# A change to a kernel

A Trainium2 kernel in raw Bass. Each change is traced through the code before it is run; then its result is given, and at the end why.

## The inputs

From the reference program:

~~~python
kernel_name = 'mk_gnn_ffn_d1_gnn_r8_8d9202'
~~~

The reference program's inputs, by name, type and shape:

~~~text
x: float32 [6250, 256]
src: int32 [206250]
dst: int32 [206250]
L0_gnn_W: float32 [256, 256]
L0_gnn_b: float32 [256]
L0_gnn_prelu_a: float32 [256]
L0_ffn_Wr: float32 [256, 8]
L0_ffn_br: float32 [8]
L0_ffn_W1: float32 [8, 256, 512]
L0_ffn_b1: float32 [8, 512]
L0_ffn_W2: float32 [8, 512, 256]
L0_ffn_b2: float32 [8, 256]
L0_ffn_gamma: float32 [256]
L0_ffn_beta: float32 [256]
~~~

## The kernel

This version passes the check below. Parts that the changes do not touch are left out, as marked.

~~~python
import itertools
from contextlib import ExitStack
import concourse.bass as bass
from concourse import mybir
ALU = mybir.AluOpType
ACT = mybir.ActivationFunctionType
AXX = mybir.AxisListType.X
F32 = mybir.dt.float32
F32R = mybir.dt.float32r
BF16 = mybir.dt.bfloat16
I32 = mybir.dt.int32
U32 = mybir.dt.uint32
ds = bass.ds
P = 128
LN_EPS = 1e-5
CAPACITY_FACTOR = 1.25
TOP_K = 2
GN = 8
GROUPS = P // GN
CPG = 3
WINDOWS = ((0, 3), (2, 6), (5, 8))
CUTS = (0, 2, 3, 5, 6, 8)
ROWS = GROUPS * CPG
STEPS = 4
SG = GROUPS // STEPS
SC = SG * CPG
PAIR = 2
# ... lines 28 to 38 left out
def gnn_ffn_kernel(nc, a, out, E):
    x, src, dst, pairs = a["x"], a["src"], a["dst"], a["pairs"]
    N, D = out.shape
    NX, _, F = a["W1"].shape
    T = -(-N // P)
    REST = N - (T - 1) * P
    KD, KF = D // P, F // P
    COLS = edge_columns(E)
    EDGES = P * COLS
# ... lines 48 to 53 left out
    WIN_AT = [sum(hi - lo for lo, hi in WIN[:j]) * SG for j in range(CPG + 1)]
# ... lines 55 to 57 left out
    RSTEPS = SEGS * USED // SC
    NRANGE = COLS // RANGE
    BATCH = P * U
    MAXB = -(-EDGES // BATCH) + 1
    BIG = float(EDGES)
    CAP = float(-(-N * CAPACITY_FACTOR // NX))
    GT = 3
# ... lines 65 to 67 left out
    ROOT_AT, KEY_AT = 13, 7
    SPLIT = HELD + 3
    HOT_AT, COUNT_AT, NEXT_AT = SPLIT + 1, SPLIT + 6, SPLIT + 18
# ... lines 71 to 76 stand in the diff
    assert HSTEPS % 2 == 0 and STEPS % 2 == 0 and KEYS <= 512 and MID <= 256
    assert CUTS == (WINDOWS[0][0], WINDOWS[1][0], WINDOWS[0][1], WINDOWS[2][0], WINDOWS[1][1], WINDOWS[2][1]) and CUTS[0] == 0 and CUTS[-1] == GN
    x1_dram = nc.dram_tensor("x1_dram", (T * P, D), F32, kind="Internal").ap()
    h_table = nc.dram_tensor("h_table", (T * P, 2 * D), F32, kind="Internal").ap()
    with ExitStack() as ctx:
        def sb(name, shape, dt=F32):
            return ctx.enter_context(nc.sbuf_tensor(name, shape, dt))
        def sem(name):
            return ctx.enter_context(nc.semaphore(name))
# ... lines 86 to 92 left out
        ones = sb("ones", [P, P])
        zero = sb("zero", [P, P])
        dinv = sb("dinv", [P, T])
        eps = sb("eps", [P, 1])
        neg_half = sb("neg_half", [P, 1])
        bias_bc = sb("bias_bc", [P, D])
# ... lines 99 to 101 left out
        W = sb("W", [P, KD, D + 1])
        Wr = sb("Wr", [P, KD, NX])
        br = sb("br", [1, NX])
        below = sb("below", [P, NCUT, ROWS])
        before = sb("before", [T, NCUT, T])
# ... lines 107 to 126 left out
        hot_src = sb("hot_src", [P, 2, P, SC], BF16)
        hot_key = sb("hot_key", [P, 2, WIN_AT[CPG]], BF16)
# ... lines 129 to 138 left out
        scale = sb("scale", [P, T])
        mvb = sb("mvb", [P, 2])
        mean = sb("mean", [P, T])
        sd = sb("sd", [P, T])
        sd1 = sb("sd1", [P, T])
        rstd = sb("rstd", [P, T])
# ... lines 145 to 147 left out
        x1 = sb("x1", [P, 2, D])
        zst = sb("zst", [P, 2, D])
        low = sb("low", [P, D])
        low_b = sb("low_b", [P, D])
        zacc = sb("zacc", [P, D])
        agg = sb("agg", [P, D])
        neg = sb("neg", [P, D])
        route = sb("route", [1, 12, NX])
        route_ix = sb("route_ix", [1, 8], U32)
        zmean = sb("zmean", [P, KD])
        wts = sb("wts", [P, TOP_K])
        b1e = sb("b1e", [P, TOP_K, KF])
# ... lines 160 to 165 left out
        def tenants(at, end=REGION_END):
# ... lines 167 to 220 left out
        W1e = room("W1e", [P, TOP_K, KD, F])
        W2e = room("W2e", [P, TOP_K, KF, D])
        W1h, W1l = (room(n, [P, TOP_K, KD, F], F32R) for n in ("W1h", "W1l"))
        W2h, W2l = (room(n, [P, TOP_K, KF, D], F32R) for n in ("W2h", "W2l"))
        zTh, zTl = (room(n, [P, 2, KD, GT * P], F32R) for n in ("zTh", "zTl"))
        gh, gl = (room(n, [P, 2, CF, GT * P], F32R) for n in ("gh", "gl"))
        gf = room("gf", [P, 2, GT * P])
        x1f, zf, zb, x1b = (room(n, [P, 2, GT, D]) for n in ("x1f", "zf", "zb", "x1b"))
        pre = room("pre", [P, GT, D])
        res = room("res", [P, 2, D])
        b2e = room("b2e", [P, TOP_K, D])
# ... lines 232 to 236 left out
        banks = [ctx.enter_context(nc.psum_tensor(f"bank{i}", [P, 512], F32)) for i in range(8)]
        h_ps, turn_ps, deg = banks[0:2], banks[2:4], banks[4]
        cum_ps, off_ps, flag_ps = banks[5], banks[6], banks[7]
        adj_ps, acc, zsum, rt_ps = banks[0:SG], banks[4:6], banks[6], banks[7]
# ... lines 241 to 299 left out
        acc_ready = sem("acc_ready")
        low_kept = sem("low_kept")
        low_biased = sem("low_biased")
        epi = sem("epi")
        sd2_made = sem("sd2_made")
        tile_in = [sem(f"tile_in{k}") for k in range(2)]
        x1_stored = [sem(f"x1_stored{k}") for k in range(2)]
        x1_out = sem("x1_out")
        zacc_clear = sem("zacc_clear")
        zsum_done = sem("zsum_done")
# ... lines 310 to 321 left out
        onehot_ready = sem("onehot_ready")
        slot_free = sem("slot_free")
        zsum_ready = sem("zsum_ready")
# ... lines 325 to 331 stand in the diff
        shift_ready = sem("shift_ready")
        z_made = sem("z_made")
        prep = sem("prep")
        z_turned = sem("z_turned")
# ... lines 336 to 346 left out
        N_FIRST = 5
        N_CONSTS = 10 + NCUT
        N_WEIGHTS = 16 * 6
# ... lines 350 to 356 stand in the diff
            eng.wait_ge(semaphore, value)
            eng.sem_inc(held, 1)
        def tile(buf, t):
            return buf[:, ds(t, 1), :].rearrange("p o d -> p (o d)")
# ... lines 361 to 366 left out
        def tab_made(eng):
            eng.wait_ge(lo_made, T - HELD)
            eng.wait_ge(lo_fixed, HELD)
        def is_dense(eng):
            eng.wait_ge(flag_ready, 1)
            return eng.value_load(flag[0:1, 0:1], min_val=0, max_val=EDGES + CPG * T * ROWS) == 0
        def by_runs(eng):
            eng.wait_ge(runs_flag_ready, 1)
            return eng.value_load(runs_flag[0:1, 0:1], min_val=0, max_val=EDGES + P * SEGS) == 0
        def block_edges(eng, d):
            return (eng.value_load(table[0:1, 0, ds(d, 1)], min_val=0, max_val=EDGES),
                    eng.value_load(table[0:1, 1, ds(d, 1)], min_val=1, max_val=MAXB),
# ... lines 379 to 384 stand in the diff
            sp.dma_start(dst_all[:, 0:COLS], dst[0:EDGES].rearrange("(p c) -> p c", p=P)).then_inc(edges_in, 16)
            with nc.allow_non_contiguous_dma(reason="the edge after each partition's last, once"):
                sp.dma_start(dst_all[:, COLS:COLS + 1], dst[COLS:COLS + EDGES].rearrange("(p c) -> p c", p=P)[:, 0:1]).then_inc(edges_in, 16)
            sp.dma_start(W[:, :, 1:D + 1], a["W"].rearrange("(k p) n -> p k n", p=P)).then_inc(w_in, 16)
            for i, (lo, hi) in enumerate(x_parts):
                sp.dma_start(xs[:, lo:hi, :], x[lo * P:hi * P, :].rearrange("(t p) d -> p t d", p=P)).then_inc(x_in[i], 16)
            sp.dma_start(Wr[:, :, :], a["Wr"].rearrange("(k p) n -> p k n", p=P)).then_inc(weights_in, 16)
            sp.dma_start(br[:, :], a["br"].rearrange("(o n) -> o n", o=1)).then_inc(weights_in, 16)
# ... lines 393 to 399 stand in the diff
                sp.dma_start(h_table.rearrange("(t p) d -> p t d", p=P), tab[:, :, :].bitcast(F32)).then_inc(h_stored, 16)
                sp.wait_ge(table_ready, 1)
                with sp.Fori(0, T) as d:
                    start, n, first = block_edges(sp, d)
                    with sp.Fori(0, n) as j:
                        b = first + j
                        at = nc.s_assert_within(start + j * BATCH, 0, EDGES, skip_runtime_bounds_check_because="a block's last batch starts before its last edge")
                        def edges(t, lo, hi):
                            return t[ds(at, BATCH)].rearrange("(p u) -> p u", u=U)[:, lo:hi]
                        for h, (lo, hi) in enumerate(PARTS):
                            sp.wait_ge(slot_free, b * U + hi)
                            sp.dma_start(src_ix[h][:, :], edges(src, lo, hi)).then_inc(src_in[h], 16)
# ... lines 412 to 427 stand in the diff
                sp.wait_ge(res_stored, t * 16 + 16)
                sp.sem_inc(res_free, 1)
            with sp.Fori(0, T // 2) as i:
                for k in range(2):
                    store(i * 2 + k, k, P)
            store(T - 1, 0, REST)
        @block.gpsimd
# ... lines 435 to 440 stand in the diff
            g.affine_select(out=ident[:, :], in_=ident[:, :], compare_op=ALU.not_equal, fill=1.0, base=0,
                            pattern=[[-1, P]], channel_multiplier=1).then_inc(first_consts, 1)
# ... lines 443 to 449 left out
            for buf, value in ((order[:, :], 0.0), (zero[:, :], 0.0), (before[:, :, :], 1.0),
# ... lines 451 to 461 left out
            def load_tile(d, k):
                g.dma_start(xin[:, k, :], x[ds(d * P, P), :]).then_inc(tile_in[k], 16)
            pool.sem_inc(low_biased, 1)
            pool.sem_inc(zsum_done, 2)
            g.memset(zacc[:, :], 0.0).then_inc(zacc_clear, 1)
            pool.wait_ge(zacc_clear, 1)
            def add_bias(d):
                hold(pool, low_kept, d + 3)
                pool.wait_ge(epi, d * EPI + (EPI + 1))
                g.tensor_tensor(low_b[:, :], low[:, :], bias_bc[:, :], ALU.add).then_inc(low_biased, 1)
            def store_x1(d, k):
                hold(pool, epi, d * EPI + (2 * EPI + 4))
                g.dma_start(x1_dram[ds(d * P, P), :], x1[:, k, :]).then_inc(x1_stored[k], 16)
            def finish_x1(k, stored):
                hold(pool, x1_stored[k], stored)
                pool.sem_inc(x1_out, 1)
            def add_z(d, k, n):
# ... lines 479 to 484 stand in the diff
                    g.tensor_copy(edge_ix[k][:, :], starts[:, ds(d, 1)]).then_inc(edge_ix_ready, 1)
                    hold(pool, edge_ix_ready, d + 1)
# ... lines 487 to 490 left out
                        bounds_check=2 * EDGES).then_inc(raw_in[k], 16)
                def add_loop(d, k):
# ... lines 493 to 503 stand in the diff
                    if ahead:
                        load_tile(d + 2, k)
                    finish_x1(k, turn * 16 + 16)
# ... lines 507 to 516 left out
                add_bias(0)
# ... lines 518 to 521 left out
                with pool.Fori(0, T // 2 - 2) as i:
                    ends(i * 2 + 1, 1, i)
                    ends(i * 2 + 2, 0, i + 1)
# ... lines 525 to 532 stand in the diff
                    g.iota(buf[:, :], pattern, base=0, channel_multiplier=m, allow_small_or_imprecise_dtypes=True).then_inc(g_consts, 1)
                pool.wait_ge(table_ready, 1)
                pool.wait_ge(h_stored, 16)
                def gathers(d, nodes):
                    load_tile(d, 0)
                    _, n, first = block_edges(pool, d)
                    with pool.Fori(0, n) as j:
                        b = first + j
                        for h, (lo, hi) in enumerate(PARTS):
# ... lines 542 to 548 left out
                    add_bias(d)
                    store_x1(d, 0)
                    finish_x1(0, d * 16 + 16)
                    add_z(d, 0, nodes)
# ... lines 553 to 559 stand in the diff
                hold(pool, done, gr * (2 * GT) + 2 * GT)
                hold(pool, z_made, gr * GT + n)
                g.tensor_tensor(zb[:, k, 0:n, :], zf[:, k, 0:n, :], bc(b2w, n), ALU.add).then_inc(prep, 1)
                g.tensor_tensor(x1b[:, k, 0:n, :], x1f[:, k, 0:n, :], bc(beta_bc, n), ALU.add).then_inc(prep, 1)
                if ahead:
                    hold(pool, prep, gr * PREP + 3 * PREP)
                    g.dma_start(x1f[:, k, 0:ahead, :], x1_group(gr + 2, ahead)).then_inc(x1_in[k], 16)
# ... lines 567 to 575 stand in the diff
            def powers_and_next(gr, k, n, ahead):
                for m in range(GT):
                    power(gr * GT + m)
                prepare(gr + 2, k, n, ahead)
# ... lines 580 to 588 left out
        def _(dve):
# ... lines 590 to 687 left out
            at = RSTEPS - 1
# ... lines 689 to 751 left out
            def fix_low(t):
                dve.wait_ge(hi_fixed, t + 1)
                v.scalar_tensor_tensor(out=low_part(t), in0=unscaled(t), scalar=scale[:, t:t + 1],
                                       in1=high_part(t).bitcast(F32), op0=ALU.mult, op1=ALU.subtract).then_inc(lo_fixed, 1)
# ... lines 756 to 768 left out
            def x1_sum(d, k, alone):
                e = d * EPI + 2 * EPI
                dve.wait_ge(epi, e)
                dve.wait_ge(acc_ready, d + 1)
# ... lines 773 to 778 stand in the diff
                v.scalar_tensor_tensor(out=agg[:, :], in0=agg[:, :], scalar=0.0, in1=neg[:, :], op0=ALU.max, op1=ALU.add).then_inc(epi, 1)
            def x1_stats(d, k, alone, loaded):
                e = d * EPI + 2 * EPI
                dve.wait_ge(epi, e + 3)
                dve.wait_ge(tile_in[k], loaded)
                dve.wait_ge(x1_out, d + (1 + alone))
                v.tensor_tensor(x1[:, k, :], xin[:, k, :], agg[:, :], ALU.add).then_inc(epi, 1)
                hold(dve, epi, e + 4)
                v.bn_stats(stats[:, :], x1[:, k, :]).then_inc(epi, 1)
                hold(dve, epi, e + 5)
                v.bn_aggr(mvb[:, :], stats[:, :]).then_inc(epi, 1)
            def x1_norm(d, k, alone):
                e = d * EPI + 2 * EPI
                hold(dve, sd2_made, d * 2 + 2)
                v.reciprocal(rstd[:, ds(d, 1)], sd[:, 0:1]).then_inc(epi, 1)
                dve.wait_ge(epi, e + 7)
                dve.wait_ge(zsum_done, d + (1 + alone))
                v.tensor_scalar(zst[:, k, :], x1[:, k, :], mvb[:, 0:1], rstd[:, ds(d, 1)], ALU.subtract, ALU.mult).then_inc(epi, 1)
            with dve.If(is_dense(dve)):
# ... lines 798 to 816 left out
                def key_rows(b, k, s, j):
                    lo, hi = WIN[j]
                    at = j * GROUPS + s * SG
# ... lines 820 to 845 left out
                for s in range(STEPS):
                    at = HOT_AT + s * (1 + CPG)
                    between[at] = lambda s=s: source_rows(0, 0, s)
                    for j in range(CPG):
                        between[at + 1 + j] = lambda s=s, j=j: key_rows(0, 0, s, j)
# ... lines 851 to 854 left out
                with dve.Fori(0, (T - 5) // 2) as i:
                    rows_of(i * 2 + 3, 1, i + 1, 2)
                    rows_of(i * 2 + 4, 0, i + 2, 2)
# ... lines 858 to 867 stand in the diff
                last_tiles({})
                v.tensor_copy(ident_r[:, :], ident[:, :]).then_inc(consts, 1)
                gs = [0]
# ... lines 871 to 876 left out
                def over_blocks(r):
                    return r[:, :].rearrange("p (o g) -> p o g", o=1).to_broadcast(shape)
# ... lines 879 to 914 left out
                with dve.Fori(0, T) as d:
                    _, n, first = block_edges(dve, d)
                    with dve.Fori(0, n) as j:
# ... lines 918 to 920 left out
                        v.tensor_scalar(dst_loc[:, :], dst_ix[:, :], block_node[:, ds(d, 1)], None, ALU.subtract).then_inc(loc_ready, 1)
                        dve.wait_ge(loc_ready, b + 1)
                        dve.sem_inc(dst_free, 1)
# ... lines 924 to 926 left out
                    x1_sum(d, 0, 1)
                    x1_stats(d, 0, 1, d * 16 + 16)
                    x1_norm(d, 0, 1)
            dve.wait_ge(epi, (T + 2) * EPI)
            v.scalar_tensor_tensor(out=shift[:, :], in0=mean[:, :], scalar=-1.0, in1=rstd[:, :], op0=ALU.mult, op1=ALU.mult).then_inc(shift_ready, 1)
            rs = [0]
            def rstep(ins):
                rs[0] += 1
                ins.then_inc(rt, 1)
            def rsettled():
# ... lines 937 to 973 stand in the diff
            rsettled()
            def split_z(g, k, n):
                for q in range(KD):
                    dve.wait_ge(zh_kept, g * KD + (KD + q + 1))
                    v.tensor_tensor(zTl[:, k, q, 0:n], zt_ps[q][:, 0:n], zTh[:, k, q, 0:n].bitcast(F32), ALU.subtract).then_inc(zl_kept, 1)
            def split_g(g, k, n):
                for c in range(CF):
                    dve.wait_ge(g_made, g * (2 * CF) + (2 * c + 10))
                    v.tensor_tensor(gl[:, k, c, 0:n], gf[:, c % 2, 0:n], gh[:, k, c, 0:n].bitcast(F32), ALU.subtract).then_inc(gl_made, 1)
            def out_stats(g, k, m):
# ... lines 984 to 986 left out
                dve.wait_ge(prep, g * PREP + (2 * PREP + 1))
                dve.wait_ge(done, t * 2 + (2 * GT + 2))
                v.tensor_tensor(pre[:, m, :], y_ps[(k * GT + m) % 2][:, 0:D], zb[:, k, m, :], ALU.add).then_inc(norm, 1)
# ... lines 990 to 995 left out
            def out_end(g, k, m):
                t = g * GT + m
                v.scalar_tensor_tensor(out=pre[:, m, :], in0=pre[:, m, :], scalar=mvf[:, m, 0:1], in1=gamma_bc[:, :],
                                       op0=ALU.subtract, op1=ALU.mult).then_inc(done, 1)
                dve.wait_ge(pow_ready, t + 1)
                dve.wait_ge(done, t * 2 + (4 * GT + 1))
                dve.wait_ge(prep, g * PREP + (2 * PREP + 2))
                dve.wait_ge(res_free, t + 1)
                v.scalar_tensor_tensor(out=res[:, (k * GT + m) % 2, :], in0=pre[:, m, :], scalar=rstdf[:, ds(t, 1)], in1=x1b[:, k, m, :],
                                       op0=ALU.mult, op1=ALU.add).then_inc(done, 1)
# ... lines 1006 to 1012 left out
            for k in range(TOP_K):
                dve.wait_ge(w_split, k + 1)
                rstep(v.tensor_tensor(W1l[:, k, :, :], W1e[:, k, :, :], W1h[:, k, :, :].bitcast(F32), ALU.subtract))
# ... lines 1016 to 1023 stand in the diff
                                         op0=ALU.mult, op1=ALU.add))
            assert rs[0] == ROUTE_END
# ... lines 1026 to 1037 left out
        def _(act):
            s = nc.scalar
            act.sem_inc(bank_kept, SG)
# ... lines 1041 to 1059 left out
            def square(t):
                act.wait_ge(y_kept, t + 1)
                s.activation(agg[:, :], xs[:, t, :], ACT.Square, scale=1.0 / ROOT, bias=y_tab[:, t, D - 1:D],
                             accum_out=xmv[:, t, 1:2]).then_inc(square_made, 1)
# ... lines 1064 to 1094 left out
            def keep_low(d, k):
                act.wait_ge(acc_ready, d + 1)
                act.wait_ge(low_biased, d + 1)
                s.activation(low[:, :], acc[k][:, D:2 * D], ACT.Copy, scale=dinv[:, ds(d, 1)]).then_inc(low_kept, 1)
            def deviation(d):
                act.wait_ge(epi, d * EPI + (2 * EPI + 6))
                s.copy(mean[:, ds(d, 1)], mvb[:, 0:1]).then_inc(sd2_made, 1)
                s.activation(sd[:, 0:1], mvb[:, 1:2], ACT.Sqrt, bias=eps[:, :]).then_inc(sd2_made, 1)
            with act.If(is_dense(act)):
# ... lines 1104 to 1106 left out
                def keep_counts(b, k, s_):
                    for j in range(SG):
                        act.wait_ge(bank_ready, b * (STEPS * SG) + (s_ * SG + j + 1 + 2 * SG))
                        at = (s_ * SG + j) * GN
# ... lines 1111 to 1131 left out
                with act.Fori(0, (T - 5) // 2) as i:
                    counts(i * 2 + 3, 1, 2)
                    counts(i * 2 + 4, 0, 2)
# ... lines 1135 to 1156 stand in the diff
                act.wait_ge(z_turned, g + 3)
                for q in range(KD):
                    s.copy(zTh[:, k, q, 0:n], zt_ps[q][:, 0:n]).then_inc(zh_kept, 1)
            def gelus(g, k, n, tiles):
                for c in tiles:
                    if c == 0:
                        act.wait_ge(y_made, g * GT + GT)
                    act.wait_ge(h1_made, g * CF + (c + 1))
                    bias = b1e[:, c // KF, c % KF:c % KF + 1]
# ... lines 1166 to 1187 stand in the diff
                    gelus(i * 2 + (k + 1), 1 - k, GT * P, range(half))
                    normalise_again(i * 2 + (k + 2), k, GT, i * 16 + 32)
                    gelus(i * 2 + (k + 1), 1 - k, GT * P, range(half, CF))
                    keep_z(i * 2 + (k + 2), k, GT * P)
            gelus(NG - 1, 1, GT * P, range(half))
            normalise_again(NG, 0, 1, (NG // 2 + 1) * 16)
            gelus(NG - 1, 1, GT * P, range(half, CF))
            keep_z(NG, 0, P)
            gelus(NG, 0, P, range(CF))
        @block.tensor
        def _(pe):
            mm = nc.tensor.matmul
            pe.sem_inc(counted, 2)
            pe.sem_inc(bank_ready, 2 * SG)
            pe.sem_inc(slot_free, U)
            pe.sem_inc(edges_turned, 1)
            pe.sem_inc(z_turned, 2)
# ... lines 1205 to 1207 left out
            for q in range(KD):
                last = mm(cum_ps[:, 0:D], ones[:, :], W[:, q, 1:D + 1], start=(q == 0), stop=(q == KD - 1))
            last.then_inc(w_mean, 1)
            def turn_x(t):
# ... lines 1212 to 1216 left out
                for q in range(KD):
                    last = nc.tensor.transpose(turn_ps[t % 2][:, q * P:(q + 1) * P], xs[:, t, q * P:(q + 1) * P], ident[:, :])
                last.then_inc(x_turned, 1)
            def make_h(t):
# ... lines 1221 to 1225 left out
                for q in range(KD):
                    last = mm(h_ps[t % 2][:, 0:D + 1], xT[t % 4][:, q * P:(q + 1) * P], W[:, q, :], start=(q == 0), stop=(q == KD - 1))
# ... lines 1228 to 1242 left out
            with pe.If(by_runs(pe)):
                for c in range(RSTEPS):
                    k = c % 2
                    pe.wait_ge(ones_ready, c * 2 + 2)
                    for q in range(SC):
                        last = mm(deg[:, 0:T], hot_src[:, k, :, q], hot_run[k][:, q // PAIR, :, q % PAIR],
# ... lines 1249 to 1253 left out
            with pe.Else():
                pe.wait_ge(consts, N_CONSTS)
                mm(deg[:, 0:T], zero[:, :], zero[:, 0:T], start=True, stop=True)
                def count(c, k):
                    pe.wait_ge(ones_ready, c * 2 + 2)
                    for q in range(SC):
                        last = mm(deg[:, 0:T], hot_src[:, k, :, q], hot_blk[k][:, :, q], start=False, stop=True, skip_group_check=True)
# ... lines 1261 to 1266 left out
            pe.sem_inc(deg_ready, 1)
            at = 6 + RSTEPS
            pe.wait_ge(consts, N_CONSTS)
            pe.wait_ge(deg_kept, 1)
            mm(cum_ps[0:T, 0:ROWS], deg_sb[:, :], ones[:, 0:ROWS], start=True, stop=True).then_inc(cum_made, 1)
            tiles(at, at + 1)
            pe.wait_ge(total_kept, 1)
            mm(off_ps[0:ROWS, 0:NCUT * T], total[:, :], before[:, :, :].rearrange("p i t -> p (i t)"), start=True, stop=True)
            for i in range(NCUT):
                last = mm(off_ps[0:ROWS, i * T:(i + 1) * T], below[:, i, :], deg_sb[:, :], start=False, stop=True, skip_group_check=True)
            last.then_inc(off_made, 1)
            tiles(at + 1, at + 4)
            pe.wait_ge(lost_made, 1)
            mm(flag_ps[0:1, 0:1], unsorted[:, :], ones[:, 0:1], start=True, stop=False)
# ... lines 1281 to 1286 stand in the diff
                    pe.wait_ge(decoded, b * 4 + 5)
                    if not first:
                        pe.wait_ge(turned_kept, b)
                    for i, row in enumerate((place_row, key_row)):
                        last = mm(edge_ps[:, i * ROWS:(i + 1) * ROWS], row[:, :], order[:, :], start=True, stop=True)
                    last.then_inc(edges_turned, 1)
                def count_edges(b, s):
                    kk = s % 2
                    pe.wait_ge(hot_ready, b * ((1 + CPG) * STEPS) + (1 + CPG) * (s + 1))
                    for g in range(SG):
                        pe.wait_ge(bank_kept, b * (STEPS * SG) + (s * SG + g + 1))
                        for j, (lo, hi) in enumerate(WIN):
                            last = mm(adj_ps[g][:, lo:hi], hot_src[:, kk, :, j * SG + g], hot_win[kk][j][:, g // PAIR, :, g % PAIR],
                                      start=(j == 0), stop=True, skip_group_check=True)
                        last.then_inc(bank_ready, 1)
                def count_first(i):
# ... lines 1303 to 1306 left out
                    for j, (lo, hi) in enumerate(WIN):
                        last = mm(first_ps[i % 3][:, lo:hi], hot_src[:, s % 2, :, j * SG + g], hot_win[s % 2][j][:, g // PAIR, :, g % PAIR],
                                  start=(j == 0), stop=True, skip_group_check=True)
                    last.then_inc(bank_ready, 1)
                def add_rows(k, lo, hi):
                    for q in range(lo, hi):
                        last = mm(acc[k][:, :], adj[k][:, q * P:(q + 1) * P], tab[:, q, :], start=(q == 0), stop=(q == T - 1), skip_group_check=True)
# ... lines 1314 to 1316 left out
                def window(d, k, following, after, leading=False):
                    for s in range(STEPS):
# ... lines 1319 to 1322 left out
                        if s == 0:
                            pe.wait_ge(loop_added, d + 1)
                            pe.wait_ge(low_kept, d + 1)
                            pe.wait_ge(epi, d * EPI + 1)
# ... lines 1327 to 1339 left out
                window(0, 0, True, True, True)
                with pe.Fori(0, T // 2 - 1) as i:
                    for k in range(2):
# ... lines 1343 to 1348 stand in the diff
                pe.wait_ge(consts, N_CONSTS + 1)
                pe.wait_ge(g_pro, G_LIM)
                for k in range(2):
                    last = nc.tensor.transpose(lim_ps[k][0:T, 0:P], lim[:, k, :], ident[:, :])
                last.then_inc(lim_turned, 1)
                pe.wait_ge(g_pro, G_SPAN)
                for k, (col, mat) in enumerate(((0, ident[0:T, 0:T]), (3, ident[0:T, 0:T]), (3, before[:, 0, :]))):
                    last = mm(table_ps[k], span[:, col:col + 1], mat, start=True, stop=True)
                last.then_inc(table_made, 1)
                pe.wait_ge(table_ready, 1)
                with pe.Fori(0, T) as d:
                    _, n, first = block_edges(pe, d)
                    pe.wait_ge(low_kept, d + 2)
                    pe.wait_ge(epi, d * EPI + EPI + 1)
                    mm(acc[0][:, :], ident_r[:, :], tile(tab, d), start=True, stop=True)
                    with pe.Fori(0, n) as j:
                        b = first + j
                        for u in range(U):
                            pe.wait_ge(onehot_ready, b * U + (u + 1 + U))
                            pe.wait_ge(rows_in[u], (b + 1) * 16)
# ... lines 1369 to 1378 stand in the diff
            last.then_inc(rt_pe, 1)
            def turn_z(g, k, n):
                pe.wait_ge(z_made, g * GT + n)
                pe.wait_ge(zh_kept, g * KD + KD)
                pe.wait_ge(zl_kept, g * KD + KD)
                for m in range(n):
                    for q in range(KD):
                        last = nc.tensor.transpose(zt_ps[q][:, m * P:(m + 1) * P], zf[:, k, m, q * P:(q + 1) * P], ident[:, :])
                last.then_inc(z_turned, 1)
# ... lines 1388 to 1399 stand in the diff
            def output(g, k, n):
                pe.wait_ge(rt, ROUTE_END)
                pe.wait_ge(gl_made, g * CF + (CF + 2))
                for m in range(n):
                    pe.wait_ge(norm, (g * GT + m) * NORM + 1)
                    terms = [(x_, w, c) for c in range(CF) for x_, w in ((gh, W2h), (gh, W2l), (gl, W2h))]
                    for i, (x_, w, c) in enumerate(terms):
# ... lines 1407 to 1416 stand in the diff
                    hidden(i * 2 + (k + 1), 1 - k, GT * P)
                    turn_z(i * 2 + (k + 2), k, GT)
                    output(i * 2 + k, k, GT)
# ... lines 1420 to 1454 left out
~~~

## The check

Each version is built for the chip and then run in the instruction-level simulator with its race detector on. The run must end, and the outputs must be finite and agree with the reference within bounds. A version can fail by a data race, a semaphore race, a deadlock, NaN or inf, wrong values, a read of memory that it has not written, or a refusal by the build. The simulator fills memory that was never written with NaN and refuses most reads of bytes that still belong to an earlier tile. The race detector takes semaphore waits and drains, with what follows from them, as order. Queue order serves between TensorE's matmuls and transposes, except in the row-tile case below; on another engine it does not order a compute instruction's write after an earlier compute instruction's read, whatever the distance. It also counts as data races, when nothing orders them, two engines on one PSUM bank and 32-partition quadrant, reads included; two matmuls from different row tiles of one tiling mode into one bank and quadrant; and two Pool instructions in which different Q7 cores both read or both write the same 16 partitions, the cores being counted from each operand's start partition. A wait on an engine's compute instruction covers its earlier compute instructions. Most reads of SBUF or PSUM bytes last written under another tensor's name are refused, padding included.

## Change 1, to the kernel above

~~~diff
--- before.py
+++ after.py
@@ -71,6 +71,7 @@
     assert COUNT_AT + GROUPS == T
     assert FIX_ENDS[-1] == HELD and FIX_ENDS[HELD - 1] < FIRST
     ROOT = float(D) ** 0.5
+    WARM = (12, 12, 8)
     CF = TOP_K * KF
     assert T % 4 == 1 and T == NG * GT + 1 and NG % 2 == 0
     assert T * P << POS_BITS < 1 << 24 and COLS % SEGS == 0 and SEG <= 256 and SEGS * USED % SC == 0
@@ -325,7 +326,9 @@
         rt = sem("rt")
         rt_pe = sem("rt_pe")
         rt_act = sem("rt_act")
-        w1_in = sem("w1_in")
+        w1_in = [sem(f"w1_in{k}") for k in range(TOP_K)]
+        b1_in = sem("b1_in")
+        last_low = sem("last_low")
         w2_in = sem("w2_in")
         w_split = sem("w_split")
         x1_in = [sem(f"x1_in{k}") for k in range(2)]
@@ -350,7 +353,8 @@
         EPI = 8
         NORM = 4
         PREP = 2
-        ROUTE_IX, ROUTE_W, ROUTE_WTS, ROUTE_W1, ROUTE_END = 18, 23, 24, 26, 29
+        ROUTE_IX, ROUTE_W, ROUTE_WTS, ROUTE_W1, ROUTE_END = 12, 16, 17, 19, 23
+        ROUTE_EXP = (3, 10, 14)
         G_LIM, G_SPAN = 9, 15
         block = ctx.enter_context(nc.Block())
         def hold(eng, semaphore, value):
@@ -379,6 +383,14 @@
                     eng.value_load(table[0:1, 2, ds(d, 1)], min_val=0, max_val=MAXB * T))
         def x1_group(g, n):
             return x1_dram[ds(g * (GT * P), n * P), :].rearrange("(t p) d -> p t d", p=P)
+        def load_expert(eng, k):
+            eng.wait_ge(rt, ROUTE_IX)
+            e = eng.value_load(route_ix[0:1, k:k + 1], min_val=0, max_val=NX - 1)
+            eng.dma_start(W1e[:, k, :, :], a["W1"][ds(e, 1), :, :].rearrange("e (k p) f -> p (e k) f", p=P)).then_inc(w1_in[k], 16)
+            with nc.allow_non_contiguous_dma(reason="512 biases, once"):
+                eng.dma_start(b1e[:, k, :], a["b1"][ds(e, 1), :].rearrange("e (k p) -> p (e k)", p=P)).then_inc(b1_in, 16)
+            eng.dma_start(W2e[:, k, :, :], a["W2"][ds(e, 1), :, :].rearrange("e (k p) d -> p (e k) d", p=P)).then_inc(w2_in, 16)
+            eng.dma_start(b2e[:, k, :], a["b2"][ds(e, 1), :].to_broadcast([P, D])).then_inc(w2_in, 16)
         @block.sync
         def _(sp):
             sp.sem_inc(res_free, 2)
@@ -393,7 +405,7 @@
             for buf, name in ((bias_bc, "b"), (slope_bc, "prelu_a"), (gamma_bc, "gamma"), (beta_bc, "beta")):
                 sp.dma_start(buf[:, :], a[name].rearrange("(o n) -> o n", o=1).to_broadcast([P, D])).then_inc(weights_in, 16)
             with sp.If(is_dense(sp)):
-                sp.wait_ge(x1_out, T + 2)
+                sp.wait_ge(acc_ready, T)
             with sp.Else():
                 tab_made(sp)
                 sp.dma_start(dst_gen[:, :], dst[0:EDGES].rearrange("(p c) -> p c", p=P)).then_inc(g_dst_in, 16)
@@ -412,16 +424,7 @@
                             if h == 0:
                                 sp.wait_ge(dst_free, b + 1)
                                 sp.dma_start(dst_ix[:, :], edges(dst, 0, U)).then_inc(dst_in, 16)
-            sp.wait_ge(x1_out, T + 2)
-            sp.wait_ge(rt, ROUTE_IX)
-            chosen = [sp.value_load(route_ix[0:1, k:k + 1], min_val=0, max_val=NX - 1) for k in range(TOP_K)]
-            for k, e in enumerate(chosen):
-                sp.dma_start(W1e[:, k, :, :], a["W1"][ds(e, 1), :, :].rearrange("e (k p) f -> p (e k) f", p=P)).then_inc(w1_in, 16)
-                with nc.allow_non_contiguous_dma(reason="512 biases, once"):
-                    sp.dma_start(b1e[:, k, :], a["b1"][ds(e, 1), :].rearrange("e (k p) -> p (e k)", p=P)).then_inc(w1_in, 16)
-            for k, e in enumerate(chosen):
-                sp.dma_start(W2e[:, k, :, :], a["W2"][ds(e, 1), :, :].rearrange("e (k p) d -> p (e k) d", p=P)).then_inc(w2_in, 16)
-                sp.dma_start(b2e[:, k, :], a["b2"][ds(e, 1), :].to_broadcast([P, D])).then_inc(w2_in, 16)
+            load_expert(sp, 0)
             def store(t, kk, n):
                 sp.wait_ge(done, t * 2 + (2 * GT * 2 + 2))
                 sp.dma_start(out[ds(t * P, n), :], res[0:n, kk, :]).then_inc(res_stored, 16)
@@ -435,6 +438,7 @@
         def _(pool):
             g = nc.gpsimd
             pool.sem_inc(x1_out, 2)
+            pool.sem_inc(prep, 2 * PREP)
             for buf, value in ((ident[:, :], 0.0), (eps[:, :], LN_EPS), (ones[:, :], 1.0), (W[:, :, 0:1], -1.0 / (D * ROOT))):
                 g.memset(buf, value).then_inc(first_consts, 1)
             pool.wait_ge(first_consts, N_FIRST - 1)
@@ -479,6 +483,9 @@
                 hold(pool, zsum_done, d + 2)
                 pool.wait_ge(epi, d * EPI + 3 * EPI)
                 g.tensor_tensor(zacc[0:n, :], zacc[0:n, :], zst[0:n, k, :], ALU.add).then_inc(zsum_done, 1)
+            def load_x1():
+                for k in range(2):
+                    g.dma_start(x1f[:, k, :, :], x1_group(k, GT)).then_inc(x1_in[k], 16)
             with pool.If(is_dense(pool)):
                 def load_edges(d, k):
                     hold(pool, raw_free, d + 1)
@@ -493,11 +500,15 @@
                     hold(pool, bank_kept, d * (STEPS * SG) + (STEPS * SG + SG))
                     own = adj[k][:, ds(d * P, P)]
                     g.tensor_tensor(own, own.bitcast(F32), ident[:, :], ALU.add).then_inc(loop_added, 1)
-                def ends(d, k, turn, ahead=True, edges=True):
+                def ends(d, k, turn, ahead=True, edges=True, last=False):
                     if edges:
                         load_edges(d + 4, k)
-                    add_bias(d)
+                    if not last:
+                        add_bias(d)
                     add_z(d - 1, 1 - k, P)
+                    if last:
+                        pool.wait_ge(acc_ready, T)
+                        load_x1()
                     if ahead:
                         add_loop(d + 2, k)
                     store_x1(d, k)
@@ -525,8 +536,7 @@
                 ends(T - 4, 1, T // 2 - 2, edges=False)
                 ends(T - 3, 0, T // 2 - 1, edges=False)
                 ends(T - 2, 1, T // 2 - 1, False, False)
-                ends(T - 1, 0, T // 2, False, False)
-                add_z(T - 1, 0, REST)
+                ends(T - 1, 0, T // 2, False, False, True)
             with pool.Else():
                 tab_made(pool)
                 for buf, pattern, m in ((gpos, [[RANGE, NRANGE]], COLS), (block_node, [[P, T]], 0), (batch_starts, [[BATCH, MAXB]], 0)):
@@ -553,7 +563,9 @@
                 with pool.Fori(0, T - 1) as d:
                     gathers(d, P)
                 gathers(T - 1, REST)
-            pool.sem_inc(prep, 2 * PREP)
+                pool.wait_ge(acc_ready, T)
+                pool.wait_ge(x1_out, T + 2)
+                load_x1()
             def bc(row, n):
                 return row[:, :].rearrange("p (o d) -> p o d", o=1).to_broadcast([P, n, D])
             def prepare(gr, k, n, ahead):
@@ -567,9 +579,8 @@
             def power(t):
                 hold(pool, norm, t * NORM + 3 * NORM)
                 g.tensor_tensor(rstdf[:, ds(t, 1)], vare[:, ds(t, 1)], neg_half[:, :], ALU.pow).then_inc(pow_ready, 1)
+            load_expert(pool, 1)
             pool.wait_ge(x1_out, T + 2)
-            for k in range(2):
-                g.dma_start(x1f[:, k, :, :], x1_group(k, GT)).then_inc(x1_in[k], 16)
             pool.wait_ge(rt, ROUTE_END)
             prepare(0, 0, GT, GT)
             prepare(1, 1, GT, GT)
@@ -773,6 +784,8 @@
                 dve.wait_ge(low_biased, d + 2)
                 v.scalar_tensor_tensor(out=agg[:, :], in0=acc[k][:, 0:D], scalar=dinv[:, ds(d, 1)], in1=low_b[:, :],
                                        op0=ALU.mult, op1=ALU.add).then_inc(epi, 1)
+                x1_slope(e)
+            def x1_slope(e):
                 dve.wait_ge(epi, e + 1)
                 v.scalar_tensor_tensor(out=neg[:, :], in0=agg[:, :], scalar=0.0, in1=slope_bc[:, :], op0=ALU.min, op1=ALU.mult).then_inc(epi, 1)
                 dve.wait_ge(epi, e + 2)
@@ -858,10 +871,25 @@
                 rows_of(T - 2, 1, (T - 2) // 2, 2)
                 rows_of(T - 1, 0, (T - 1) // 2, 2, False)
                 x1_norm(T - 3, 0, 0)
-                for d in range(T - 2, T):
-                    x1_sum(d, d % 2, 0)
-                    x1_stats(d, d % 2, 0, (d // 2 + 1) * 16)
-                    x1_norm(d, d % 2, 0)
+                x1_sum(T - 2, 1, 0)
+                x1_stats(T - 2, 1, 0, (T // 2) * 16)
+                x1_norm(T - 2, 1, 0)
+                e = (T - 1) * EPI + 2 * EPI
+                dve.wait_ge(epi, e)
+                dve.wait_ge(acc_ready, T)
+                v.scalar_tensor_tensor(out=neg[:, :], in0=acc[0][:, D:2 * D], scalar=dinv[:, T - 1:T], in1=bias_bc[:, :],
+                                       op0=ALU.mult, op1=ALU.add).then_inc(last_low, 1)
+                dve.wait_ge(last_low, 1)
+                v.scalar_tensor_tensor(out=agg[:, :], in0=acc[0][:, 0:D], scalar=dinv[:, T - 1:T], in1=neg[:, :],
+                                       op0=ALU.mult, op1=ALU.add).then_inc(epi, 1)
+                x1_slope(e)
+                x1_stats(T - 1, 0, 0, (T // 2 + 1) * 16)
+                dve.wait_ge(sd2_made, (T - 1) * 2 + 1)
+                v.reciprocal(rstd[:, T - 1:T], sd[:, 0:1]).then_inc(epi, 1)
+                dve.wait_ge(epi, e + 7)
+                dve.wait_ge(zsum_done, T - 1)
+                v.tensor_scalar(zst[:, 0, :], x1[:, 0, :], mvb[:, 0:1], rstd[:, T - 1:T], ALU.subtract, ALU.mult).then_inc(epi, 1)
+                dve.wait_ge(sd2_made, (T - 1) * 2 + 2)
             with dve.Else():
                 pro[0] = among
                 last_scales()
@@ -937,37 +965,42 @@
                 dve.wait_ge(rt, rs[0])
             def row(i, n=NX):
                 return route[0:1, i, 0:n]
-            def softmax(out_row, in_row, n, acts):
-                rstep(v.tensor_reduce(row(8, 1), in_row, AXX, ALU.max))
-                rsettled()
-                rstep(v.tensor_scalar(row(9, n), in_row, row(8, 1), None, ALU.subtract))
-                dve.wait_ge(rt_act, acts)
-                rstep(v.tensor_reduce(row(8, 1), row(10, n), AXX, ALU.add))
-                rsettled()
-                rstep(v.reciprocal(row(8, 1), row(8, 1)))
-                rsettled()
-                rstep(v.tensor_scalar(out_row, row(10, n), row(8, 1), None, ALU.mult))
-                rsettled()
+            def cell(i):
+                return route[0:1, 8, i:i + 1]
             dve.wait_ge(zsum_ready, 1)
             rstep(v.tensor_scalar(zmean[:, :], zsum[:, 0:KD], 1.0 / N, None, ALU.mult))
             dve.wait_ge(rt_pe, 1)
-            rstep(v.tensor_tensor(row(0), rt_ps[0:1, 0:NX], br[:, :], ALU.add))
+            rstep(v.scalar_tensor_tensor(out=row(0), in0=rt_ps[0:1, 0:NX], scalar=-1.0, in1=br[:, :], op0=ALU.mult, op1=ALU.subtract))
             rsettled()
-            softmax(row(1), row(0), NX, 1)
-            rstep(v.tensor_scalar(row(2), row(1), float(N), None, ALU.mult))
+            rstep(v.tensor_reduce(cell(0), row(0), AXX, ALU.min))
+            assert rs[0] == ROUTE_EXP[0]
+            dve.wait_ge(rt_act, 1)
+            rstep(v.reciprocal(cell(2), cell(1)))
+            rsettled()
+            rstep(v.tensor_scalar(row(2), row(10), cell(2), float(N), ALU.mult, ALU.mult))
+            rstep(v.tensor_scalar(row(1), row(10), cell(2), None, ALU.mult))
             rsettled()
             rstep(v.reciprocal(row(3), row(2)))
             rsettled()
             rstep(v.tensor_scalar(row(4), row(3), CAP, 1.0, ALU.mult, ALU.min))
             rsettled()
-            rstep(v.tensor_tensor(row(5), row(1), row(4), ALU.mult))
+            rstep(v.scalar_tensor_tensor(out=row(5), in0=row(1), scalar=-1.0, in1=row(4), op0=ALU.mult, op1=ALU.mult))
             rsettled()
-            softmax(row(6), row(5), NX, 2)
+            rstep(v.tensor_reduce(cell(3), row(5), AXX, ALU.min))
+            assert rs[0] == ROUTE_EXP[1]
+            dve.wait_ge(rt_act, 2)
             rstep(v.max(row(7), row(6)))
             rsettled()
             rstep(v.max_index(route_ix[:, :], row(7), row(6)))
             assert rs[0] == ROUTE_IX
-            softmax(row(11, TOP_K), row(7, TOP_K), TOP_K, 3)
+            rstep(v.reciprocal(cell(5), cell(4)))
+            rsettled()
+            rstep(v.tensor_scalar(row(9, TOP_K), row(7, TOP_K), cell(5), -1.0, ALU.mult, ALU.mult))
+            assert rs[0] == ROUTE_EXP[2]
+            dve.wait_ge(rt_act, 3)
+            rstep(v.reciprocal(cell(7), cell(6)))
+            rsettled()
+            rstep(v.tensor_scalar(row(11, TOP_K), row(10, TOP_K), cell(7), None, ALU.mult))
             assert rs[0] == ROUTE_W
             dve.wait_ge(rt_pe, 2)
             rstep(v.tensor_copy(wts[:, :], rt_ps[:, 64:64 + TOP_K]))
@@ -1016,8 +1049,10 @@
             assert rs[0] == ROUTE_W1 and TOP_K == 2
             split_z(1, 1, GT * P)
             split_g(0, 0, GT * P)
-            dve.wait_ge(w_split, 3 * TOP_K)
-            rstep(v.tensor_tensor(W2l[:, :, :, :], W2e[:, :, :, :], W2h[:, :, :, :].bitcast(F32), ALU.subtract))
+            for k in range(TOP_K):
+                dve.wait_ge(w_split, TOP_K + k + 1)
+                rstep(v.scalar_tensor_tensor(out=W2l[:, k, :, :], in0=W2e[:, k, :, :], scalar=wts[:, k:k + 1],
+                                             in1=W2h[:, k, :, :].bitcast(F32), op0=ALU.mult, op1=ALU.subtract))
             rstep(v.tensor_scalar(b2w[:, :], b2e[:, 0, :], wts[:, 0:1], None, ALU.mult))
             rsettled()
             rstep(v.scalar_tensor_tensor(out=b2w[:, :], in0=b2e[:, 1, :], scalar=wts[:, 1:2], in1=b2w[:, :],
@@ -1135,22 +1170,25 @@
                 counts(T - 2, 1, 2)
                 counts(T - 1, 0, 2, False)
                 deviation(T - 3)
-                for d in range(T - 2, T):
-                    keep_low(d, d % 2)
-                    deviation(d)
+                keep_low(T - 2, 1)
+                deviation(T - 2)
+                act.wait_ge(epi, (T - 1) * EPI + (2 * EPI + 6))
+                s.activation(sd[:, 0:1], mvb[:, 1:2], ACT.Sqrt, bias=eps[:, :]).then_inc(sd2_made, 1)
+                s.copy(mean[:, T - 1:T], mvb[:, 0:1]).then_inc(sd2_made, 1)
             with act.Else():
                 last_tiles({})
                 with act.Fori(0, T) as d:
                     keep_low(d, 0)
                     deviation(d)
-            for i, (at, n) in enumerate(((4, NX), (13, NX), (20, TOP_K))):
-                act.wait_ge(rt, at)
-                s.activation(route[0:1, 10, 0:n], route[0:1, 9, 0:n], ACT.Exp).then_inc(rt_act, 1)
-            def normalise_again(g, k, n, loaded):
+            def exponents(i, out, in_, n, least, total_at):
+                act.wait_ge(rt, ROUTE_EXP[i])
+                s.activation(route[0:1, out, 0:n], route[0:1, in_, 0:n], ACT.Exp, bias=least, scale=-1.0,
+                             accum_out=route[0:1, 8, total_at:total_at + 1]).then_inc(rt_act, 1)
+            def normalise_again(g, k, n, loaded, first=0):
                 act.wait_ge(x1_in[k], loaded)
                 act.wait_ge(z_turned, g + 1)
                 act.wait_ge(prep, g * PREP + PREP)
-                for m in range(n):
+                for m in range(first, n):
                     t = g * GT + m
                     s.activation(zf[:, k, m, :], x1f[:, k, m, :], ACT.Identity, scale=rstd[:, ds(t, 1)], bias=shift[:, ds(t, 1)]).then_inc(z_made, 1)
             def keep_z(g, k, n):
@@ -1166,22 +1204,25 @@
                     s.activation(gh[:, k, c, 0:n], h1_ps[c % 4][:, 0:n], ACT.Gelu, bias=bias).then_inc(g_made, 1)
                     act.wait_ge(gl_made, g * CF + (c + 1))
                     s.activation(gf[:, c % 2, 0:n], h1_ps[c % 4][:, 0:n], ACT.Gelu, bias=bias).then_inc(g_made, 1)
+            exponents(0, 10, 0, NX, route[0:1, 8, 0:1], 1)
             act.wait_ge(shift_ready, 1)
-            normalise_again(0, 0, GT, 16)
+            normalise_again(0, 0, GT - 1, 16)
+            exponents(1, 6, 5, NX, route[0:1, 8, 3:4], 4)
+            normalise_again(0, 0, GT, 16, GT - 1)
+            exponents(2, 10, 9, TOP_K, route[0:1, 9, 0:1], 6)
+            s.activation(sd1[:, 0:1], eps[:, :], ACT.Gelu)
+            keep_z(0, 0, GT * P)
             normalise_again(1, 1, GT, 16)
-            keep_z(0, 0, GT * P)
-            act.wait_ge(w1_in, 16 * 2 * TOP_K)
             for k in range(TOP_K):
+                act.wait_ge(w1_in[k], 16)
                 s.copy(W1h[:, k, :, :], W1e[:, k, :, :]).then_inc(w_split, 1)
             keep_z(1, 1, GT * P)
+            act.wait_ge(b1_in, 16 * TOP_K)
+            gelus(0, 0, GT * P, range(CF))
             act.wait_ge(rt, ROUTE_WTS)
             act.wait_ge(w2_in, 16 * 2 * TOP_K)
             for k in range(TOP_K):
-                s.activation(W2e[:, k, :, :], W2e[:, k, :, :], ACT.Copy, scale=wts[:, k:k + 1]).then_inc(w_split, 1)
-            act.wait_ge(w_split, 2 * TOP_K)
-            for k in range(TOP_K):
-                s.copy(W2h[:, k, :, :], W2e[:, k, :, :]).then_inc(w_split, 1)
-            gelus(0, 0, GT * P, range(CF))
+                s.activation(W2h[:, k, :, :], W2e[:, k, :, :], ACT.Copy, scale=wts[:, k:k + 1]).then_inc(w_split, 1)
             half = CF // 2
             with act.Fori(0, NG // 2 - 1) as i:
                 for k in range(2):
@@ -1281,6 +1322,9 @@
             mm(flag_ps[0:1, 0:1], lost[:, :], ones[0:ROWS, 0:1], start=False, stop=True).then_inc(flag_made, 1)
             tiles(at + 4, SPLIT)
             pe.wait_ge(weights_in, N_WEIGHTS)
+            def stay_warm(n):
+                for _ in range(n):
+                    mm(banks[2][:, :], hot_src[:, 0, :, 0], hot_key[:, 0, 0:512], start=True, stop=True)
             pe.wait_ge(flag_ready, 1)
             with pe.If(is_dense(pe)):
                 def turn_edges(b, first=False):
@@ -1343,6 +1387,14 @@
                         window(i * 2 + (k + 1), 1 - k, True, True)
                 window(T - 2, 1, True, False)
                 window(T - 1, 0, False, False)
+                stay_warm(WARM[0])
+                pe.wait_ge(zsum_done, T + 1)
+                for q in range(KD):
+                    mm(zsum[:, q:q + 1], zacc[:, q * P:(q + 1) * P], ones[:, 0:1], start=True, stop=True, skip_group_check=True)
+                pe.wait_ge(epi, (T + 2) * EPI)
+                for q in range(KD):
+                    last = mm(zsum[:, q:q + 1], zst[0:REST, 0, q * P:(q + 1) * P], ones[0:REST, 0:1], start=False, stop=True, skip_group_check=True)
+                last.then_inc(zsum_ready, 1)
             with pe.Else():
                 tiles(SPLIT, T)
                 tab_made(pe)
@@ -1369,10 +1421,10 @@
                             mm(acc[0][:, :], onehot[:, u, :], rows[:, u, :], start=False, stop=True, skip_group_check=True).then_inc(slot_free, 1)
                     pe.wait_ge(slot_free, (first + n + 1) * U)
                     pe.sem_inc(acc_ready, 1)
-            pe.wait_ge(zsum_done, T + 2)
-            for q in range(KD):
-                last = mm(zsum[:, q:q + 1], zacc[:, q * P:(q + 1) * P], ones[:, 0:1], start=True, stop=True)
-            last.then_inc(zsum_ready, 1)
+                pe.wait_ge(zsum_done, T + 2)
+                for q in range(KD):
+                    last = mm(zsum[:, q:q + 1], zacc[:, q * P:(q + 1) * P], ones[:, 0:1], start=True, stop=True)
+                last.then_inc(zsum_ready, 1)
             pe.wait_ge(rt, 1)
             for q in range(KD):
                 last = mm(rt_ps[0:1, 0:NX], zmean[:, q:q + 1], Wr[:, q, :], start=(q == 0), stop=(q == KD - 1))
@@ -1388,12 +1440,14 @@
             def hidden(g, k, n):
                 pe.wait_ge(zl_kept, g * KD + 2 * KD)
                 for e in range(TOP_K):
-                    pe.wait_ge(rt, ROUTE_WTS + 1 + e)
+                    pe.wait_ge(w_split, e + 1)
                     for f in range(KF):
                         c = e * KF + f
                         pe.wait_ge(g_made, g * (2 * CF) + (2 * c + 2))
-                        terms = [(w, z, q) for q in range(KD) for w, z in ((W1h, zTh), (W1h, zTl), (W1l, zTh))]
+                        terms = [(W1h, z, q) for q in range(KD) for z in (zTh, zTl)] + [(W1l, zTh, q) for q in range(KD)]
                         for i, (w, z, q) in enumerate(terms):
+                            if f == 0 and i == 2 * KD:
+                                pe.wait_ge(rt, ROUTE_WTS + 1 + e)
                             last = mm(h1_ps[c % 4][:, 0:n], w[:, e, q, f * P:(f + 1) * P], z[:, k, q, 0:n],
                                       start=(i == 0), stop=(i == len(terms) - 1))
                         last.then_inc(h1_made, 1)
@@ -1407,10 +1461,12 @@
                         last = mm(y_ps[(k * GT + m) % 2][:, 0:D], x_[:, k, c, m * P:(m + 1) * P], w[:, c // KF, c % KF, :],
                                   start=(i == 0), stop=(i == len(terms) - 1))
                     last.then_inc(y_made, 1)
+            stay_warm(WARM[1])
             turn_z(0, 0, GT)
             pe.wait_ge(rt, ROUTE_W)
             mm(rt_ps[:, 64:64 + TOP_K], ones[0:1, :], route[0:1, 11, 0:TOP_K], start=True, stop=True).then_inc(rt_pe, 1)
             turn_z(1, 1, GT)
+            stay_warm(WARM[2])
             hidden(0, 0, GT * P)
             with pe.Fori(0, NG // 2 - 1) as i:
                 for k in range(2):
~~~

### Trace

1. The diff, hunk by hunk.
 - `WARM`: counts for dummy matmuls.
 - Semaphores: `w1_in` is split per expert; `b1_in` and `last_low` are new.
 - Route constants are renumbered; `ROUTE_EXP` is new.
 - `load_expert` is new and called by SP (0) and Pool (1). It touches `W1e`, `b1e`, `W2e`, `b2e`.
 - SP's dense wait changes from `x1_out` to `acc_ready`.
 - Pool: the initial `prep` increment moves to the top and `load_x1` moves earlier. The last `ends` drops `add_bias(T-1)`, and `add_z(T-1)` is dropped.
 - DVE: `x1_slope` is split out, and the last dense tile is written out by hand (`neg`, `agg`, `zst`, `rstd`).
 - DVE router: new steps over `route` cells. `W2l` is now scaled per expert.
 - ACT: the last tile swaps Sqrt and copy; `exponents`, a Gelu into `sd1`, and a new order follow. `W2h` is scaled directly.
 - PE: `stay_warm` into `banks[2]`. The dense `zsum` becomes two passes. `hidden` reorders its terms.

2. Route counts. `zmean` 1, logits 2, min 3 = `ROUTE_EXP[0]`. Reciprocal 4, rows 2 and 1 make 6, reciprocal 7, row 4 is 8, row 5 is 9, min 10 = `ROUTE_EXP[1]`. `max` 11, `max_index` 12 = `ROUTE_IX`. Reciprocal 13, row 9 is 14 = `ROUTE_EXP[2]`. Reciprocal 15, row 11 is 16 = `ROUTE_W`. `wts` 17, two `W1l` 19, two `W2l` 21, two `b2w` 23 = `ROUTE_END`. All agree. Row 0 holds the negated logits, and Exp with scale -1 and bias min(row 0) gives exp(logit - max). The signs agree.

3. Prep and `x1f`. `prep` starts at 4, and ACT waits for `g*2+2`, so groups 0 and 1 pass on the initial value as before. `load_x1` reads x1 rows of tiles 0 to 5. Pool has executed `finish_x1` for every tile through T-2 by then, so those stores have landed. `acc_ready >= T` covers PE's reads of `adj` and `tab`. The exact region layout is in lines left out.

4. `stay_warm`. It reads `hot_src` (128x128, bf16) and 512 columns of `hot_key`, and writes bank 2. Is bank 2 still read by ACT? It is `adj_ps[2]`, whose counts for block T-1 must be kept before the last `add_rows`. The later bank names `h1_ps`, `zt_ps`, `y_ps` are in lines left out, so the later calls are not settled here.

5. Last tile, first half. `neg` is written after `epi >= e`, which covers all of tile T-2's use of it. `last_low` orders `neg` before `agg`. `mean` for T-1 comes second on ACT, and the closing wait `(T - 1) * 2 + 2` on `sd2_made` covers it before `shift` reads `mean`. This closes.

6. Last tile, `zst`. The new code has `dve.wait_ge(zsum_done, T - 1)` before writing `zst[:, 0, :]`. Does this order the write after the previous reader of slot 0? That reader is Pool's `add_z(T-3)`.
 - `zsum_done` starts at 2, and `add_z(d)` holds `d + 2` and raises it to `d + 3`. So `add_z(T-4)` gives T-1 and `add_z(T-3)` gives T.
 - The old call `x1_norm(T-1, 0, 0)` waited `d + (1 + alone)` = T. For a middle tile d=10 it waits 11, which `add_z(8)` meets. The new wait is one short.

7. Is the missing order supplied elsewhere? `add_z(T-3)` stands in `ends(T-2, ...)`, after `add_bias(T-2)`, and waits `epi >= (T-3)*8+24`. DVE's `x1_norm(T-3)` therefore precedes it, and any cover must be a DVE wait after that. All of those are printed.
 - `low_biased >= T` in `x1_sum(T-2)`: met by `add_bias(T-2)`, queued before `add_z(T-3)`. The old `x1_sum(T-1)` waited for `add_bias(T-1)`, which follows `add_z(T-3)`; that wait is gone.
 - `x1_out >= T` in `x1_stats(T-1)`: `x1_out` starts at 2, so T comes with `finish_x1` of tile T-3, at the end of `ends(T-3)`. That is before `add_z(T-3)`.
 - `tile_in[0]`: `load_tile(T-1, 0)` is issued in `ends(T-3)`, too early as well.
 - `zsum_done` in `x1_norm(T-2)`: also T-1.
 - `acc_ready >= T`: PE's printed waits in `window` are `loop_added`, `low_kept` and `epi`. The last `add_loop` is in `ends(T-3)`. `low_kept` leads to ACT's `low_biased` waits, at most T-1 in `keep_low(T-2)`, which is `add_bias(T-3)`. Some lines of `window` are left out, but Pool's increments after `add_z(T-3)` are only `zsum_done`, the x1 stores with `x1_out`, `held` and `x1_in`.
 - `sd2_made`: ACT waits on `epi`, which is DVE's own.
 So Pool reads `zst[0:128, 0, :]` for tile T-3 and DVE overwrites the same bytes with tile T-1, with no order between them. This is a write after a read across engines.

8. `zsum`. `acc[k][:, :]` is a 512-column bank fed by `tab[:, q, :]` of width 2D, so D = 256 and KD = 2. The first pass issues `start=True` for q=0 and then for q=1 in the same bank and quadrants. The Trainium skill's PSUM page states that a first-flag matmul clears the written bits of the whole 2 KiB bank over its quadrants. After q=1 the bit of column 0 is clear.
 The second pass, `start=False` on column 0, therefore overwrites the sum of the first T-1 tiles with the REST rows alone. Column 1 still adds. `skip_group_check=True` turns off the group check. `zmean` column 0 is then wrong and feeds the router: a second fault, in values.

9. Remaining places. `w_split` reaches 2 after `W1h` and 4 after `W2h`. DVE waits `TOP_K + k + 1` = 3 and 4, and PE waits `e + 1`. `W2h` is scaled by `wts`, and `W2l` is `W2e*wts - W2h`; these are consistent. ACT waits `w1_in[k]` for 16 and `b1_in` for 32, matching one and two DMAs. `gelus(0)` now precedes `W2h`; it waits on `gl_made`, and `split_g(0)` precedes the `W2l` wait on DVE, so there is no cycle. `output` waits `ROUTE_END`.

10. Weighing. Two faults stand in the dense path. The `zst` overwrite is met first: it lies before `epi` reaches `(T + 2) * EPI`, which the second `zsum` pass awaits. It lacks order whatever the timing. If the detector let it through because Pool has long finished, wrong routing would follow from step 8. The forecast is a data race on `zst` slot 0 between Pool's `add_z(T-3)` and DVE's last normalisation, with wrong values behind it.

Verdict before the run: it fails with a data race (chance of passing: 3 in 100).

### Result

The version failed with a data race.

~~~text
RaceCondition: Single-core race (core 0)
WRITE(zst) without proper synchronization with prior op READ(zst) which is Pool instruction #369, but this WRITE is only synchronized with Pool instructions through #368.
Prior Instruction I-631 :  PL TensorTensor wait:S[epi]>=392 out=[dt.float32@zacc_set:[[256, 128], [1, 256]]] in=[dt.float32@zacc_set:[[256, 128], [1, 256]], dt.float32@zst_set:[[512, 128], [1, 256]]] op=AluOpType.add  update:S[zsum_done]++1
Current Instruction I-2113 : DVE TensorScalarPtr wait:S[zsum_done]>=48 out=[dt.float32@zst_set:[[512, 128], [1, 256]]] in=[dt.float32@x1_set:[[512, 128], [1, 256]], dt.float32@mvb_set:[[2, 128], [1, 1]], dt.float32@rstd_set+48:[[49, 128], [1, 1]]] op0=AluOpType.subtract reverse0=False op1=AluOpType.mult reverse1=False apply_transpose=False is_tensor_scalar_addr=False is_scalar_tensor_tensor=False is_tensor_tensor_scan=False negate_second_output=False  update:S[epi]++1
~~~

## Trying a fix

Steps 6 and 7 found this race: Pool #369 is `add_z(T-3)` at `epi>=392`, and DVE I-2113 waits for 48, T - 1 with T = 49, where 49 is needed. Step 8's cleared `zsum` bit, the same tail's second fault, is mended too.

~~~diff
--- before.py
+++ after.py
@@ -888,5 +888,5 @@
                 v.reciprocal(rstd[:, T - 1:T], sd[:, 0:1]).then_inc(epi, 1)
                 dve.wait_ge(epi, e + 7)
-                dve.wait_ge(zsum_done, T - 1)
+                dve.wait_ge(zsum_done, T)
                 v.tensor_scalar(zst[:, 0, :], x1[:, 0, :], mvb[:, 0:1], rstd[:, T - 1:T], ALU.subtract, ALU.mult).then_inc(epi, 1)
                 dve.wait_ge(sd2_made, (T - 1) * 2 + 2)
@@ -1391,5 +1391,5 @@
                 pe.wait_ge(zsum_done, T + 1)
                 for q in range(KD):
-                    mm(zsum[:, q:q + 1], zacc[:, q * P:(q + 1) * P], ones[:, 0:1], start=True, stop=True, skip_group_check=True)
+                    mm(zsum[:, q:q + 1], zacc[:, q * P:(q + 1) * P], ones[:, 0:1], start=(q == 0), stop=True, skip_group_check=True)
                 pe.wait_ge(epi, (T + 2) * EPI)
                 for q in range(KD):
~~~

`add_z(T-3)` raises `zsum_done` from 48 to 49 and needs nothing of tile T-1, so the wait closes the race without a cycle. With one `start`, column 1 finds its bit clear and overwrites, and the second pass adds to both columns. The remaining risk lies in left-out lines: the later users of `banks[2]` under `stay_warm`, and the tenants that the earlier `x1f` load replaces. Passing is more likely than not. Chance of passing: 77 in 100.

The patched version stopped with an error in the simulator.

~~~text
RuntimeError: Attempt to update semaphore #201 b1_in in software dma but it must start at 0 and instead its value is 16
~~~

### A second try, on top of the first

The first fault is gone: the run no longer reports `zst` and now stops at one that it hid. The message says that #201 `b1_in` held 16 when a software DMA first updated it, where 0 is required. `load_expert` runs twice: `load_expert(sp, 0)` issues from SP, whose DMAs are hardware generated, and adds 16; `load_expert(pool, 1)` then issues from Pool, which is the software path. The change set this off by sharing `b1_in` and `w2_in` between the two calls, whereas `w1_in[k]` is split by expert. The Trainium skill's DMA page asks for a dedicated semaphore that is 0 at first use. `w2_in` repeats the slip with two DMAs per call. A repair must give each issuing engine its own semaphores. Splitting both by expert keeps the two issuers, with ACT waiting for 16 and 32 per expert.

~~~diff
--- before.py
+++ after.py
@@ -328,7 +328,7 @@
         rt_act = sem("rt_act")
         w1_in = [sem(f"w1_in{k}") for k in range(TOP_K)]
-        b1_in = sem("b1_in")
+        b1_in = [sem(f"b1_in{k}") for k in range(TOP_K)]
         last_low = sem("last_low")
-        w2_in = sem("w2_in")
+        w2_in = [sem(f"w2_in{k}") for k in range(TOP_K)]
         w_split = sem("w_split")
         x1_in = [sem(f"x1_in{k}") for k in range(2)]
@@ -389,7 +389,7 @@
             eng.dma_start(W1e[:, k, :, :], a["W1"][ds(e, 1), :, :].rearrange("e (k p) f -> p (e k) f", p=P)).then_inc(w1_in[k], 16)
             with nc.allow_non_contiguous_dma(reason="512 biases, once"):
-                eng.dma_start(b1e[:, k, :], a["b1"][ds(e, 1), :].rearrange("e (k p) -> p (e k)", p=P)).then_inc(b1_in, 16)
-            eng.dma_start(W2e[:, k, :, :], a["W2"][ds(e, 1), :, :].rearrange("e (k p) d -> p (e k) d", p=P)).then_inc(w2_in, 16)
-            eng.dma_start(b2e[:, k, :], a["b2"][ds(e, 1), :].to_broadcast([P, D])).then_inc(w2_in, 16)
+                eng.dma_start(b1e[:, k, :], a["b1"][ds(e, 1), :].rearrange("e (k p) -> p (e k)", p=P)).then_inc(b1_in[k], 16)
+            eng.dma_start(W2e[:, k, :, :], a["W2"][ds(e, 1), :, :].rearrange("e (k p) d -> p (e k) d", p=P)).then_inc(w2_in[k], 16)
+            eng.dma_start(b2e[:, k, :], a["b2"][ds(e, 1), :].to_broadcast([P, D])).then_inc(w2_in[k], 16)
         @block.sync
         def _(sp):
@@ -1218,9 +1218,10 @@
                 s.copy(W1h[:, k, :, :], W1e[:, k, :, :]).then_inc(w_split, 1)
             keep_z(1, 1, GT * P)
-            act.wait_ge(b1_in, 16 * TOP_K)
+            for k in range(TOP_K):
+                act.wait_ge(b1_in[k], 16)
             gelus(0, 0, GT * P, range(CF))
             act.wait_ge(rt, ROUTE_WTS)
-            act.wait_ge(w2_in, 16 * 2 * TOP_K)
             for k in range(TOP_K):
+                act.wait_ge(w2_in[k], 32)
                 s.activation(W2h[:, k, :, :], W2e[:, k, :, :], ACT.Copy, scale=wts[:, k:k + 1]).then_inc(w_split, 1)
             half = CF // 2
~~~

Pool's software DMAs now meet semaphores that nothing else raises, so each starts at 0. The sums are one DMA for `b1_in[k]` and two for `w2_in[k]`, and `w_split` still carries both `b2e` rows to DVE. Two more semaphores are taken. What remains open is the tail after routing: the banks under the later `stay_warm` calls and the values. The run has already passed the race and reached the expert loads, which favours passing. Chance of passing: 80 in 100.

The patched version passed the check.

The run confirms the two patches together under the check; the patched version was not run on a chip. They cure the race and the semaphore fault and give up no part of the change. The `zsum` hunk was never run alone, so only the code speaks for it. "A repair must give each issuing engine its own semaphores" is too strong: issuing both loads from one engine would also end the sharing.

## Why change 1 failed

Before the change, `x1_norm` waited `d + (1 + alone)`, which is T here. `x1_sum(T - 1)` also waited for `add_bias(T - 1)`, which Pool issued after the reader. Both orders went.

The deciding rule comes from the check's message and the Trainium skill's architecture page: engines run in parallel, and unsynchronised access to the same memory is a real hazard. A chip could therefore feed tile 48's values into tile 46's sum. Whether the timing ever allows it is not run.

The second fault that the runs showed has its own rule, from the simulator's message: a semaphore that a software DMA updates must be 0 at its first such update. Before the change SP issued all the expert loads, so `w1_in` and `w2_in` met no software DMA.

The trace in hindsight. The forecast of the race was right. Step 6 decided it, and step 7 ruled out the other waits.

Step 7 has one false phrase: Pool's later increments "are only `zsum_done`, the x1 stores with `x1_out`, `held` and `x1_in`". Pool later also raises `w1_in[1]`, `b1_in`, `w2_in`, `prep` and `pow_ready`, but after the routing that needs this write. Its `acc_ready` item leaned on left-out lines of `window`; the message confirms the missing order.

Step 9 matched the totals of `b1_in` but did not ask which engines raise it, and so missed the second fault. Step 10's count of two faults is therefore one short. Step 8's `zsum` fault was mended before any run could show it in the values. Step 4's bank names stay unprinted, but the patched version keeps all three `stay_warm` calls and passed.

To carry over. When a loop's last trip is written out by hand, recompute each wait from the semaphore's initial count and the previous reader of that buffer slot, and list the waits on other engines that went with the removed calls. When a load moves to another engine, check also who else raises its semaphore, not only the total.
